# A change to a kernel

A Trainium2 kernel in Tile for eight cores. Each change is traced through the code before it is run; then its result is given, and at the end why.

## The inputs

From the reference program:

~~~python
kernel_name = 'mk_prb_d2_jaxref_r8_fef1eb'
~~~

The reference program's inputs, by name, type and shape, before any split over the cores:

~~~text
L0_attn_x: bfloat16 [4, 1024, 128]
L0_attn_log_A_real: bfloat16 [128, 64]
L0_attn_A_imag: bfloat16 [128, 64]
L0_attn_C_re: bfloat16 [128, 64]
L0_attn_C_im: bfloat16 [128, 64]
L0_attn_log_dt: bfloat16 [128]
L0_attn_D: bfloat16 [128]
L0_attn_ln_w: bfloat16 [128]
L0_attn_ln_b: bfloat16 [128]
L0_ffn_Wg: bfloat16 [8, 128]
L0_ffn_W1: bfloat16 [8, 341, 128]
L0_ffn_W2: bfloat16 [8, 341, 128]
L0_ffn_W3: bfloat16 [8, 128, 341]
L1_attn_W_query: bfloat16 [128, 128]
L1_attn_W_key: bfloat16 [128, 128]
L1_attn_W_value: bfloat16 [128, 128]
L1_ffn_Wg: bfloat16 [128, 8]
L1_ffn_bg: bfloat16 [8]
L1_ffn_Wt: bfloat16 [128, 1]
L1_ffn_bt: bfloat16 [1]
L1_ffn_W1: bfloat16 [8, 128, 512]
L1_ffn_b1: bfloat16 [8, 512]
L1_ffn_W2: bfloat16 [8, 512, 128]
L1_ffn_b2: bfloat16 [8, 128]
~~~

## The kernel

This version passes the check below. Parts that the changes do not touch are left out, as marked.

~~~python
import math
import concourse.bass as bass
from concourse import mybir
from concourse.masks import make_identity
BF = mybir.dt.bfloat16
F32 = mybir.dt.float32
ACTF = mybir.ActivationFunctionType
ALU = mybir.AluOpType
AX = mybir.AxisListType
ET = mybir.EngineType
GROUPS = [list(range(8))]
CORES = ("core_a", "core_b", "hbm")
MAGIC = 12582912.0
TWO_PI = 2.0 * math.pi
# ... lines 15 to 17 left out
GELU_SET = "gelu_apprx_tanh_and_others"
EXP_SET = "exp_and_others"
LNEXP_SET = "natural_log_exp_and_others"
def input_shard_spec():
    return {
# ... lines 23 to 27 left out
        "L0_attn_log_dt": (CORES,),
        "L0_ffn_W1": (CORES, None, None),
        "L0_ffn_W2": (CORES, None, None),
        "L0_ffn_W3": (CORES, None, None),
    }
def bc(ap, axis, n):
    ap = ap.unsqueeze(axis)
    shape = list(ap.shape)
    shape[axis] = n
    return ap.broadcast_to(shape)
def kernel(tc, ins, outs):
    nc = tc.nc
    ins = {k: v[tuple(slice(None) for _ in v.shape)] for k, v in ins.items()}
    with (
        tc.sbuf_pool(name="sb", bufs=1) as sb,
        tc.sbuf_pool(name="wk", bufs=3) as wk,
# ... lines 44 to 49 left out
    ):
        body(tc, nc, ins, outs, sb, wk, dr, ps1, ps2, pacc, pmisc)
def body(tc, nc, ins, outs, sb, wk, dr, ps1, ps2, pacc, pmisc):
    V, S, G, T = nc.vector, nc.scalar, nc.gpsimd, nc.tensor
    def view(t, shape):
        n = 1
        for s in shape[1:]:
            n *= s
        ap = t[0 : shape[0], 0:n]
        if len(shape) == 3:
            ap = ap.rearrange("p (a b) -> p a b", a=shape[1])
        elif len(shape) == 4:
            ap = ap.rearrange("p (a b c) -> p a b c", a=shape[1], b=shape[2])
        return ap
    def bank(pool, tag, shape, dtype=F32):
        t = pool.tile([128, 512 if dtype == F32 else 1024], dtype, name=tag, tag=tag)
        return view(t, shape)
    def misc(shape, dtype=F32):
        return bank(pmisc, "misc", shape, dtype)
    def h1b(shape=(128, 512), dtype=F32):
        return bank(ps1, "h1", shape, dtype)
    def h2b(shape=(128, 512), dtype=F32):
        return bank(ps2, "h2", shape, dtype)
    def accb(shape=(128, 512), dtype=F32):
        return bank(pacc, "acc", shape, dtype)
    SPD, ACD = nc.sync.dma_start, nc.scalar.dma_start
    x = sb.tile([128, 4, 128], BF, name="x")
    prmA_n = sb.tile([24, 128], BF, name="prmA_n")
    prmB_n = sb.tile([16, 128], BF, name="prmB_n")
    ldt = sb.tile([8, 2], BF, name="ldt")
    w12a = sb.tile([128, 2, 2, 128], BF, name="w12a")
    w12c = sb.tile([128, 2, 128], BF, name="w12c")
    w3n = sb.tile([128, 384], BF, name="w3n")
    wg0 = sb.tile([8, 128], BF, name="wg0")
# ... lines 84 to 100 stand in the diff
    lnw = sb.tile([128, 128], BF, name="lnw")
    lnb = sb.tile([128, 128], BF, name="lnb")
    for t, nme in ((dB, "L0_attn_D"), (lnw, "L0_attn_ln_w"), (lnb, "L0_attn_ln_b")):
        SPD(out=t[:], in_=ins[nme].partition_broadcast(128))
    wqkv = sb.tile([128, 3, 128], BF, name="wqkv")
    for i, nme in enumerate(["L1_attn_W_query", "L1_attn_W_key", "L1_attn_W_value"]):
        SPD(out=wqkv[:, i], in_=ins[nme][:, :])
    b1n = sb.tile([32, 128], BF, name="b1n")
    SPD(out=b1n[:], in_=ins["L1_ffn_b1"].rearrange("e (c f) -> (e c) f", f=128))
    b2n = sb.tile([8, 128], BF, name="b2n")
    SPD(out=b2n[:], in_=ins["L1_ffn_b2"][:, :])
    wgt = sb.tile([128, 9], BF, name="wgt")
    SPD(out=wgt[:, 0:8], in_=ins["L1_ffn_Wg"][:, :])
    SPD(out=wgt[:, 8:9], in_=ins["L1_ffn_Wt"][:, :])
# ... lines 115 to 131 stand in the diff
    G.memset(flip[:], 0.0)
    G.affine_select(
        out=flip[:], in_=flip[:], compare_op=ALU.not_equal, fill=1.0, base=-127, pattern=[[1, 128]], channel_multiplier=1
# ... lines 135 to 149 stand in the diff
    xc = sb.tile([128, 8, 64], BF, name="xc")
    ys = sb.tile([128, 8, 64], BF, name="ys")
    yc = sb.tile([128, 8, 64], BF, name="yc")
    xsend = sb.tile([128, 512], BF, name="xsend")
    xall = sb.tile([128, 8, 512], BF, name="xall")
    xo = [sb.tile([128, 128], BF, name=f"xo{t}") for t in range(4)]
    og = [sb.tile([128, 8, 128], BF, name=f"og{t}") for t in range(4)]
    AG = "R p f -> S p R f"
    A2A = "R p S f -> S p R f"
    shared = [w[:] for w in wall] + [xc[:], yc[:], xall[:]] + [o[:] for o in og]
    with tc.collective(replica_groups=GROUPS, shared_outs=shared, sems=10) as cc:
        def gather(slot, dst, src):
            n = cc.remote_dma_broadcast_einops(dst, src, remote_sem=cc.sems[slot], repeat=AG)
            cc.wait_inc(cc.sems[slot], n, acquire=[dst])
        def a2a(slot, dst, src):
            n = cc.remote_dma_broadcast_einops(dst, src, remote_sem=cc.sems[slot], rearrange=A2A)
            cc.wait_inc(cc.sems[slot], n, acquire=[dst])
        st0 = sb.tile([128, 4, 6], F32, name="st0")
        mv = sb.tile([128, 4, 2], F32, name="mv")
        for t in range(4):
            V.bn_stats(st0[:, t], x[:, t])
        for t in range(4):
            V.bn_aggr(mv[:, t], st0[:, t])
        lgv = sb.tile([128, 4], F32, name="lgv")
        rstd = sb.tile([128, 4], F32, name="rstd")
        S.activation(lgv[:], mv[:, :, 1], ACTF.Ln, bias=eps[:])
        S.activation(rstd[:], lgv[:], ACTF.Exp, scale=-0.5)
# ... lines 177 to 182 stand in the diff
            for i in range(2):
                if c < 2:
                    T.transpose(pw[:, i * n : i * n + k], w12a[:, i, c], ident[:])
                else:
                    T.transpose(pw[:, i * n : i * n + n], w12c[0:n, i], ident[0:n, 0:n])
            T.transpose(pw[:, 2 * n : 2 * n + 128], w3n[:, c * 128 : (c + 1) * 128], ident[:])
            return pw[:, 0 : 2 * n + 128]
        pw0 = wchunk(0)
        S.copy(wch[0][:], pw0)
# ... lines 192 to 230 stand in the diff
            cnt[0] += 1
            return sm[:, cnt[0] - 1]
        def vtt(a, b, op):
            o = small()
            V.tensor_tensor(o, a, b, op)
            return o
        def gtt(a, b, op):
            o = small()
            G.tensor_tensor(o, a, b, op)
            return o
        def gts(a, s1, op0, s2=None, op1=None):
            o = small()
            if s2 is None:
                G.tensor_scalar(o, a, s1, None, op0)
            else:
                G.tensor_scalar(o, a, s1, s2, op0, op1)
            return o
        alpha = vtt(av, dtv, ALU.mult)
        wt = small()
# ... lines 250 to 255 stand in the diff
        V.tensor_tensor(lg[:], bc(sE[:], 1, 4), bc(mv[:, :, 0], 2, 8), ALU.mult)
        V.tensor_tensor(lg[:], pl[:, 0:4], lg[:], ALU.subtract)
        m8 = sb.tile([128, 4, 8], F32, name="m8")
        for t in range(4):
            V.max(m8[:, t], lg[:, t])
        msum = sb.tile([128, 4], F32, name="msum")
# ... lines 262 to 285 stand in the diff
        ks2 = sb.tile([128, 2, 8], F32, name="ks2")
        ab2 = sb.tile([128, 2, 8], F32, name="ab2")
        sn2 = sb.tile([128, 2, 8], F32, name="sn2")
        cs2 = sb.tile([128, 2, 8], F32, name="cs2")
        ra = sb.tile([128, 8, 128], F32, name="ra")
# ... lines 291 to 369 stand in the diff
            S.activation(ra[:], rr[:], ACTF.Abs)
        def bg_sin():
            S.activation(sint[:], rr[:], ACTF.Sin, scale=TWO_PI)
        def bg_cos():
            S.activation(cost[:], ra[:], ACTF.Sin, scale=-TWO_PI, bias=halfpi[:])
        def bg_vt(ri):
            V.tensor_tensor(vt[:, :, ri], mag[:], (cost, sint)[ri][:], ALU.mult)
        def bg_et(half):
            pe = misc([128, 8, 128], BF)
            for i in range(8):
                p, ri = half * 4 + i // 2, i % 2
                T.transpose(pe[:, i], vt[:, p, ri], ident[:])
            S.copy(et[:, half * 4 : half * 4 + 4].rearrange("p a b m -> p (a b) m"), pe)
        def bg_k():
            pk = misc([16, 128])
            for p in range(8):
                for ri in range(2):
                    o = p * 32 + ri * 16
                    T.matmul(pk, wkm[:, o : o + 16], vt[:, p, ri], start=(p == 0 and ri == 0), stop=(p == 7 and ri == 1))
            V.tensor_copy(krev[:, 127:255], pk)
            SPD(out=kd[:], in_=krev[:])
            kap = kd[:]
            SPD(out=hank[:], in_=bass.AP(kap.tensor, kap.offset, [[1, 128], [256, 16], [1, 128]]))
        xcv = xc[:].rearrange("p r (t h) -> p (r t) h", h=16)
        def bg_stage1():
            pS = misc([128, 2, 8, 32])
            for p in range(8):
                for hh in range(2):
                    for ri in range(2):
                        T.matmul(
                            pS[hh * 64 : hh * 64 + 64, ri, p],
                            et[:, p, ri, hh * 64 : hh * 64 + 64],
                            xcv[:, :, 2 * p + hh],
                            start=True,
                            stop=True,
                        )
            t1 = sb.tile([128, 2, 8, 32], F32, name="t1")
            t2 = sb.tile([128, 2, 8, 32], F32, name="t2")
            spv = sp[:].rearrange("p a (b c) j -> p a b (c j)", c=4)
            for ri in range(2):
                V.tensor_tensor(t1[:, ri], pS[:, ri], bc(d["pr"], 2, 32), ALU.mult)
                V.tensor_tensor(t2[:, ri], pS[:, ri], bc(d["pi"], 2, 32), ALU.mult)
            V.tensor_tensor(spv[:, 0], t1[:, 0], t2[:, 1], ALU.subtract)
            V.scalar_tensor_tensor(
                spv[:, 1].rearrange("p a b -> p (a b)"),
                t1[:, 1].rearrange("p a b -> p (a b)"),
                -1.0,
                t2[:, 0].rearrange("p a b -> p (a b)"),
# ... lines 418 to 434 stand in the diff
                S.copy(hb[sl, hh].rearrange("p a b c -> p (a b c)"), hs[sl, 0:2].rearrange("p a c j -> p (a c j)"))
        def bg_stage3():
            pY = misc([128, 16, 32])
            for h in range(16):
                p, hh = h // 2, h % 2
                T.matmul(pY[:, h], hank[:, h], xcv[:, :, h], start=True, stop=False)
                T.matmul(pY[:, h], vt[:, p, 0], hb[:, hh, 0, p], start=False, stop=False)
                T.matmul(pY[:, h], vt[:, p, 1], hb[:, hh, 1, p], start=False, stop=True)
            S.copy(ys[:].rearrange("p s (t h) -> p (s t) h", h=16), pY.rearrange("p h c -> p c h"))
            a2a(4, yc[:], ys[:])
        xd = sb.tile([128, 4, 128], F32, name="xd")
        xb = sb.tile([128, 4, 128], F32, name="xb")
        r = sb.tile([128, 4, 128], F32, name="r")
        def bg_xd():
            G.tensor_tensor(xd[:], xn[:], bc(dB[:], 1, 4), ALU.mult)
            G.tensor_tensor(xd[:], xd[:], xn[:], ALU.add)
            G.tensor_tensor(xb[:], x[:], bc(lnb[:], 1, 4), ALU.add)
        def stats(src, name):
            st = sb.tile([128, 4, 6], F32, name=name + "_st")
            m = sb.tile([128, 4, 2], F32, name=name + "_mv")
            ve = sb.tile([128, 4], F32, name=name + "_ve")
            rs = sb.tile([128, 4], F32, name=name + "_rs")
            for t in range(4):
                V.bn_stats(st[:, t], src[:, t])
            for t in range(4):
                V.bn_aggr(m[:, t], st[:, t])
            V.tensor_scalar(ve[:], m[:, :, 1], 1e-5, None, ALU.add)
            G.tensor_tensor(rs[:], ve[:], mhalf[:], ALU.pow)
            return m, rs
        def bg_r1():
            V.tensor_tensor(
                r[:].rearrange("p t (r h) -> p t r h", r=8),
                yc[:].rearrange("p r (t h) -> p t r h", t=4),
                xd[:].rearrange("p t (r h) -> p t r h", r=8),
                ALU.add,
            )
            d["lnr"] = stats(r, "lnr")
        def bg_r2():
            m, rs = d["lnr"]
            for t in range(4):
                V.tensor_scalar(r[:, t], r[:, t], m[:, t, 0:1], rs[:, t : t + 1], ALU.subtract, ALU.mult)
            G.tensor_tensor(r[:], r[:], bc(lnw[:], 1, 4), ALU.mult)
            G.tensor_tensor(xb[:], r[:], xb[:], ALU.add)
        w1b = sb.tile([128, 8, 512], BF, name="w1b")
        w2b = sb.tile([128, 8, 4, 128], BF, name="w2b")
        def bg_loads():
            SPD(out=w1b[:], in_=ins["L1_ffn_W1"].rearrange("e d f -> d e f"))
            SPD(
                out=w2b[:].rearrange("p e c d -> p (e c) d"),
                in_=ins["L1_ffn_W2"].rearrange("e (c f) d -> f (e c) d", f=128),
            )
        b1T = sb.tile([128, 32], F32, name="b1T")
# ... lines 487 to 493 stand in the diff
            T.transpose(pq[:, 0:32], b1n[:], ident[0:32, 0:32])
            for i in range(2):
# ... lines 496 to 503 stand in the diff
            T.matmul(pm[:, 128:256], cm[:], wqkv[:, 2], start=True, stop=True)
            V.tensor_copy(mt0[:], pm[:, 0:1])
            V.tensor_scalar(mt[:], pm[:, 0:128], mt0[:], None, ALU.subtract)
# ... lines 507 to 520 stand in the diff
        pend = []
        def w3_step(e, c, hid):
            n = CH[c]
            for t in range(4):
                T.matmul(
                    po[:, t],
                    hid[0:n, t * 128 : (t + 1) * 128],
                    wall[c][0:n, e, 2 * CS[c] : 2 * CS[c] + 128],
                    start=(e == 0 and c == 0 and t == 0),
                    stop=(e == 7 and c == 2 and t == 3),
                    skip_group_check=True,
                )
        def moe0_step(s):
            c, e = s // 8, s % 8
            n = CH[c]
            p1 = h1b()
            p2 = h2b()
            T.matmul(p1[0:n], wall[c][:, e, 0:n], xnT[:], start=True, stop=True)
            T.matmul(p2[0:n], wall[c][:, e, CS[c] : CS[c] + n], xg[e][:], start=True, stop=True)
# ... lines 540 to 546 stand in the diff
            else:
                V.tensor_tensor(hid[0:n], sl_[0:n], p2[0:n], ALU.mult)
            pend.append((e, c, hid))
# ... lines 550 to 573 stand in the diff
            moe0_step(s)
            if s + 2 < 8:
                make_xg(s + 2)
            for f in BG0.get(s, ()):
# ... lines 578 to 593 stand in the diff
        G.memset(xsend[0:1, :], 1.0)
        gather(5, xall[:], xsend[:])
        gl = sb.tile([128, 4, 9], F32, name="gl")
        gm = sb.tile([128, 4], F32, name="gm")
        ge = sb.tile([128, 4, 8], F32, name="ge")
        gd = sb.tile([128, 4, 8], F32, name="gd")
        th1 = sb.tile([128, 4], F32, name="th1")
        g1s = sb.tile([128, 4], F32, name="g1s")
        w1s = sb.tile([128, 4], F32, name="w1s")
        w1z = sb.tile([128, 4], F32, name="w1z")
        wv = sb.tile([128, 4, 8], F32, name="wv")
        wvb = sb.tile([128, 4, 8], BF, name="wvb")
        wT = sb.tile([8, 512], BF, name="wT")
        acc = sb.tile([128, 4, 128], F32, name="acc1")
        def f_gate1():
            pl1 = misc([128, 4, 9])
            for t in range(4):
                T.matmul(pl1[:, t], xn1T[:, t * 128 : (t + 1) * 128], wgt[:], start=True, stop=False)
                T.matmul(pl1[:, t], ones[0:1, :], bgt[:], start=False, stop=True)
            V.tensor_copy(gl[:], pl1)
            V.tensor_reduce(gm[:], gl[:, :, 0:8], AX.X, ALU.max)
            V.tensor_tensor(ge[:], gl[:, :, 0:8], bc(gm[:], 2, 8), ALU.subtract)
        def f_gate2():
            S.activation(ge[:], ge[:], ACTF.Tanh, scale=0.5)
            S.activation(th1[:], gl[:, :, 8], ACTF.Tanh, scale=0.5)
            V.tensor_scalar(gd[:], ge[:], -1.0, 1.0, ALU.mult, ALU.add)
            V.reciprocal(gd[:], gd[:])
            V.scalar_tensor_tensor(ge[:], ge[:], 1.0, gd[:], ALU.add, ALU.mult)
            V.tensor_scalar(th1[:], th1[:], 0.0625, 0.0625, ALU.mult, ALU.add)
            V.tensor_reduce(g1s[:], ge[:], AX.X, ALU.add)
            V.reciprocal(g1s[:], g1s[:])
            V.tensor_tensor(ge[:], ge[:], bc(g1s[:], 2, 8), ALU.mult)
            V.tensor_tensor(ge[:], ge[:], bc(th1[:], 2, 8), ALU.subtract)
            V.tensor_scalar(ge[:], ge[:], 0.0, None, ALU.max)
            V.tensor_reduce(w1s[:], ge[:], AX.X, ALU.add)
            V.tensor_scalar(w1z[:], w1s[:], 0.0, None, ALU.is_equal)
            V.tensor_tensor(w1s[:], w1s[:], w1z[:], ALU.add)
            V.reciprocal(w1s[:], w1s[:])
            V.tensor_tensor(wv[:], ge[:], bc(w1s[:], 2, 8), ALU.mult)
            G.tensor_copy(wvb[:], wv[:])
        def f_b2a():
            pwT = misc([8, 512], BF)
            for t in range(4):
                T.transpose(pwT[:, t * 128 : (t + 1) * 128], wvb[:, t], ident[:])
            V.tensor_copy(wT[:], pwT)
        def f_b2b():
            pb2 = misc([128, 4, 128])
            for t in range(4):
                T.matmul(pb2[:, t], wT[:, t * 128 : (t + 1) * 128], b2n[:], start=True, stop=True)
            V.tensor_tensor(acc[:], acc[:], pb2, ALU.add)
# ... lines 644 to 649 left out
        def f_kt():
            pk_ = misc([128, 512])
            T.matmul(pk_, mt[:], xn1T[:], start=True, stop=True)
            V.tensor_copy(kT[:], pk_)
        def xsl(s, lo, hi):
            return xpair[:, bass.ds(base, 1), s, lo:hi].rearrange("p a b -> p (a b)")
        def f_v(s):
            pv = misc([128, 4, 128])
            for i in range(4):
                T.matmul(pv[:, i], xsl(s, i * 128, i * 128 + 128), wv0[:], start=True, stop=True)
            V.tensor_copy(vv[:, s * 4 : s * 4 + 4, 0:128], pv)
        def f_max(t, s):
            ps = misc([128, 512])
            T.matmul(ps, kT[:, t * 128 : (t + 1) * 128], xsl(s, 0, 512), start=True, stop=True)
            V.tensor_reduce(mx[:, t, s : s + 1], ps, AX.X, ALU.max)
        def f_m1():
            V.tensor_tensor(mxn[:], mx[:, :, 0], mx[:, :, 1], ALU.max)
            V.tensor_scalar(mxb[:], mxn[:], -1.0, None, ALU.mult)
        def f_m2():
            pmx = misc([1, 512], BF)
            for t in range(4):
                T.transpose(pmx[:, t * 128 : (t + 1) * 128], mxb[:, t : t + 1], ident[:])
            V.tensor_copy(kT[0:1, :], pmx)
        def w2_step(e, c, hh, eo):
            for t in range(4):
                T.matmul(
                    eo[:, t], hh[:, t * 128 : (t + 1) * 128], w2b[:, e, c], start=(c == 0 and t == 0), stop=(c == 3 and t == 3),
                    skip_group_check=True,
                )
            if c == 3:
                for t in range(4):
                    V.scalar_tensor_tensor(
                        acc[:, t], eo[:, t], wv[:, t, e : e + 1], (x1 if e == 0 else acc)[:, t], ALU.mult, ALU.add
                    )
        BG1 = {
# ... lines 685 to 699 stand in the diff
            if c == 0:
                eos[e] = h1b((128, 4, 128))
            ph = h2b()
            T.matmul(ph, w1b[:, e, c * 128 : (c + 1) * 128], xn1T[:], start=True, stop=True)
            hh = wk.tile([128, 512], BF, name="hh")
            S.activation(hh[:], ph, ACTF.Gelu_apprx_tanh, bias=b1T[:, s : s + 1])
            pend.append((e, c, hh, eos[e]))
            if len(pend) > 2:
                w2_step(*pend.pop(0))
            for f in BG1.get(s, ()):
                f()
        S.preload_act_table_set(EXP_SET)
        def st(t, s):
            ps = h2b([128, 4, 128])
            for i in range(4):
                T.matmul(
                    ps[:, i], xsl(s, i * 128, i * 128 + 128), kT[:, t * 128 : (t + 1) * 128], start=True, stop=True
                )
            pT = wk.tile([128, 4, 128], BF, name="pT", bufs=4)
            S.activation(pT[:], ps, ACTF.Exp, scale=1.0 / math.sqrt(128.0))
            return pT
        rden = sb.tile([128, 4], F32, name="rden")
        outv = outs[0].rearrange("b (h t p) d -> t p (b h) d", h=2, t=4)
        def finish(t, pTs):
            pv = misc([128, 129])
            for i in range(8):
                T.matmul(pv, pTs[i // 4][:, i % 4], vv[:, i, 0:129], start=(i == 0), stop=(i == 7))
            V.reciprocal(rden[:, t : t + 1], pv[:, 128:129])
            V.scalar_tensor_tensor(xo[t][:], pv[:, 0:128], rden[:, t : t + 1], acc[:, t], ALU.mult, ALU.add)
            gather(6 + t, og[t][:], xo[t][:])
            SPD(out=outv[t], in_=og[t][:])
        first = [st(0, 0), st(0, 1)]
# ... lines 732 to 739 left out
~~~

## The check

Each version is built for the chip and then run in the instruction-level simulator with its race detector on. The run must end, and the outputs must be finite and agree with the reference within bounds. A version can fail by a data race, a semaphore race, a deadlock, NaN or inf, wrong values, a read of memory that it has not written, or a refusal by the build. The simulator fills memory that was never written with NaN and refuses most reads of bytes that still belong to an earlier tile. Tile gives a tile its slot at its first write; tiles of one tag take their slots in the order in which the code first writes them, while other ready work may be reordered; a deadlock over slots is found when the kernel is built. The race detector takes semaphore waits and drains, with what follows from them, as order. Queue order serves between TensorE's matmuls and transposes, except in the row-tile case below; on another engine it does not order a compute instruction's write after an earlier compute instruction's read, whatever the distance. It also counts as data races, when nothing orders them, two engines on one PSUM bank and 32-partition quadrant, reads included; two matmuls from different row tiles of one tiling mode into one bank and quadrant; and two Pool instructions in which different Q7 cores both read or both write the same 16 partitions, the cores being counted from each operand's start partition. A wait on an engine's compute instruction covers its earlier compute instructions. Most reads of SBUF or PSUM bytes last written under another tensor's name are refused, padding included.

## Change 1, to the kernel above

~~~diff
--- before.py
+++ after.py
@@ -84,17 +84,22 @@
     def row(nme):
         return ins["L0_attn_" + nme].flatten().rearrange("(p q) -> p q", p=8)
     S.preload_act_table_set(LNEXP_SET)
+    dummy = sb.tile([128, 512], BF, name="dummy")
+    ones = sb.tile([128, 128], BF, name="ones")
+    V.memset(dummy[:], 0.0)
+    V.memset(ones[:], 1.0)
     V.memset(w12c[64:128], 0.0)
+    V.memset(w3n[:, 341:384], 0.0)
     SPD(out=x[:], in_=ins["L0_attn_x"][0].rearrange("(t p) d -> p t d", p=128))
-    for i, nme in enumerate(["L0_ffn_W1", "L0_ffn_W2"]):
-        SPD(out=w12a[:, i], in_=ins[nme][0, 0:256, :].rearrange("(c p) d -> p c d", p=128))
+    SPD(out=ldt[:], in_=ins["L0_attn_log_dt"].rearrange("(p q) -> p q", p=8))
+    SPD(out=w12a[:, 0], in_=ins["L0_ffn_W1"][0, 0:256, :].rearrange("(c p) d -> p c d", p=128))
+    ACD(out=prmA_n[8:16, :], in_=row("log_A_real"))
+    ACD(out=w12a[:, 1], in_=ins["L0_ffn_W2"][0, 0:256, :].rearrange("(c p) d -> p c d", p=128))
+    ACD(out=wg0[:], in_=ins["L0_ffn_Wg"][:, :])
     SPD(out=w3n[:, 0:341], in_=ins["L0_ffn_W3"][0])
-    for i, nme in enumerate(["L0_ffn_W1", "L0_ffn_W2"]):
-        SPD(out=w12c[0:85, i], in_=ins[nme][0, 256:341, :])
-    ACD(out=prmA_n[8:16, :], in_=row("log_A_real"))
-    ACD(out=ldt[:], in_=ins["L0_attn_log_dt"].rearrange("(p q) -> p q", p=8))
-    ACD(out=prmA_n[16:24, :], in_=row("A_imag"))
-    SPD(out=wg0[:], in_=ins["L0_ffn_Wg"][:, :])
+    G.dma_start(out=prmA_n[16:24, :], in_=row("A_imag"))
+    SPD(out=w12c[0:85, 0], in_=ins["L0_ffn_W1"][0, 256:341, :])
+    SPD(out=w12c[0:85, 1], in_=ins["L0_ffn_W2"][0, 256:341, :])
     SPD(out=prmB_n[0:8, :], in_=row("C_re"))
     SPD(out=prmB_n[8:16, :], in_=row("C_im"))
     dB = sb.tile([128, 128], BF, name="dB")
@@ -115,17 +120,12 @@
     bgt = sb.tile([1, 9], BF, name="bgt")
     SPD(out=bgt[:, 0:8], in_=ins["L1_ffn_bg"].unsqueeze(0))
     SPD(out=bgt[:, 8:9], in_=ins["L1_ffn_bt"].unsqueeze(0))
-    dummy = sb.tile([128, 512], BF, name="dummy")
-    ones = sb.tile([128, 128], BF, name="ones")
-    V.memset(dummy[:], 0.0)
-    V.memset(ones[:], 1.0)
     eps = sb.tile([128, 1], F32, name="eps")
     V.memset(eps[:], 1e-5)
     halfpi = sb.tile([128, 1], F32, name="halfpi")
     V.memset(halfpi[:], math.pi / 2)
     mhalf = sb.tile([128, 4], F32, name="mhalf")
     V.memset(mhalf[:], -0.5)
-    V.memset(w3n[:, 341:384], 0.0)
     ident = sb.tile([128, 128], BF, name="ident")
     make_identity(nc, ident[:])
     flip = sb.tile([128, 128], BF, name="flip")
@@ -135,15 +135,23 @@
     )
     iota_f = sb.tile([128, 128], F32, name="iota_f")
     G.iota(iota_f[:], [[1, 128]], base=0, channel_multiplier=0, allow_small_or_imprecise_dtypes=True)
-    hident = sb.tile([128, 128], BF, name="hident")
-    G.tensor_scalar(hident[:], ident[:], 0.5, None, ALU.mult)
     vv = sb.tile([128, 8, 132], BF, name="vv")
+    cm = sb.tile([128, 128], BF, name="cm")
+    wkm = sb.tile([128, 256], BF, name="wkm")
+    krev = sb.tile([16, 256], BF, name="krev")
+    hs = sb.tile([128, 4, 32, 8], F32, name="hs")
+    hb = sb.tile([128, 2, 2, 8, 32], BF, name="hb")
     G.memset(vv[:, :, 128:129], 1.0)
+    G.tensor_copy(cm[:], ident[:])
+    G.tensor_scalar(cm[0:1, :], ident[0:1, :], 1.0, None, ALU.subtract)
+    G.memset(wkm[:], 0.0)
+    G.memset(krev[:], 0.0)
+    G.memset(hs[:, :, :, 0], 0.0)
     pwarm = accb()
-    def warm(n):
+    def warm(n, dst=None):
         for _ in range(n):
-            T.matmul(pwarm, ones[:], dummy[:], start=True, stop=True)
-    warm(7)
+            T.matmul(pwarm if dst is None else dst, ones[:], dummy[:], start=True, stop=True)
+    warm(5)
     wch = [sb.tile([128, 2 * CS[c] + 128], BF, name=f"wch{c}") for c in range(3)]
     wall = [sb.tile([128, 8, 2 * CS[c] + 128], BF, name=f"wall{c}") for c in range(3)]
     xs = sb.tile([128, 8, 4, 16], BF, name="xs")
@@ -177,6 +185,9 @@
         px = misc([128, 512], BF)
         for t in range(4):
             T.transpose(px[:, t * 128 : (t + 1) * 128], x[:, t], ident[:])
+        V.tensor_copy(prmA_n[0:8, :].rearrange("p (a b) -> p a b", a=2), bc(ldt[:], 2, 64))
+        pA = h1b([128, 1024], BF)
+        T.transpose(pA[:, 0:24], prmA_n[:], ident[0:24, 0:24])
         def wchunk(c):
             n, k = CS[c], CH[c]
             pw = h2b([128, 1024], BF)
@@ -192,39 +203,32 @@
         gather(0, wall[0][:], wch[0][:])
         xT = sb.tile([128, 512], BF, name="xT")
         V.tensor_copy(xT[:], px)
-        V.tensor_copy(prmA_n[0:8, :].rearrange("p (a b) -> p a b", a=2), bc(ldt[:], 2, 64))
+        prmA = sb.tile([128, 24], F32, name="prmA")
+        V.tensor_copy(prmA[:], pA[:, 0:24])
         xn = sb.tile([128, 4, 128], BF, name="xn")
         for t in range(4):
             V.tensor_scalar(xn[:, t], x[:, t], mv[:, t, 0:1], rstd[:, t : t + 1], ALU.subtract, ALU.mult)
-        pA = h1b([128, 1024], BF)
-        T.transpose(pA[:, 0:24], prmA_n[:], ident[0:24, 0:24])
-        T.transpose(pA[:, 32:40], wg0[:], ident[0:8, 0:8])
-        pw1 = wchunk(1)
-        pxs = misc([128, 4, 128])
-        T.matmul(pxs.rearrange("p a b -> p (a b)"), flip[:], xn[:].rearrange("p a b -> p (a b)"), start=True, stop=True)
-        pxn = h1b([128, 1024], BF)
-        for t in range(4):
-            T.transpose(pxn[:, t * 128 : (t + 1) * 128], xn[:, t], ident[:])
-        prmA = sb.tile([128, 40], F32, name="prmA")
-        V.tensor_copy(prmA[:, 0:24], pA[:, 0:24])
-        wgT = sb.tile([128, 8], BF, name="wgT")
-        V.tensor_copy(wgT[:], pA[:, 32:40])
         adt = sb.tile([128, 2, 8], F32, name="adt")
         S.activation(adt[:].rearrange("p a b -> p (a b)"), prmA[:, 0:16], ACTF.Exp)
         dtv, av, aim = adt[:, 0], adt[:, 1], prmA[:, 16:24]
-        V.tensor_copy(xs[:].rearrange("p s t h -> p t s h"), pxs.rearrange("p t (s h) -> p t s h", s=8))
-        S.copy(wch[1][:], pw1)
-        xnT = sb.tile([128, 512], BF, name="xnT")
-        S.copy(xnT[:], pxn[:, 0:512])
-        a2a(1, xc[:], xs[:].rearrange("p s t h -> p s (t h)"))
-        gather(2, wall[1][:], wch[1][:])
-        pl = misc([128, 5, 8])
+        pg = h1b([128, 1024], BF)
+        T.transpose(pg[:, 0:8], wg0[:], ident[0:8, 0:8])
+        wgT = sb.tile([128, 8], BF, name="wgT")
+        pw1 = wchunk(1)
+        pxn = misc([128, 1024], BF)
+        for t in range(4):
+            T.transpose(pxn[:, t * 128 : (t + 1) * 128], xn[:, t], ident[:])
+        pxs = misc([128, 4, 128])
+        T.matmul(pxs.rearrange("p a b -> p (a b)"), flip[:], xn[:].rearrange("p a b -> p (a b)"), start=True, stop=True)
+        pl = h1b([128, 5, 8])
         for t in range(4):
             T.matmul(pl[:, t], xT[:, t * 128 : (t + 1) * 128], wgT[:], start=True, stop=True)
         T.matmul(pl[:, 4], ones[:], wgT[:], start=True, stop=True)
         pw2 = wchunk(2)
         pB = h1b([128, 1024], BF)
         T.transpose(pB[:, 0:16], prmB_n[:], ident[0:16, 0:16])
+        warm(4)
+        S.copy(wch[1][:], pw1)
         sm = sb.tile([128, 80, 8], F32, name="sm")
         cnt = [0]
         def small():
@@ -250,6 +254,13 @@
         V.scalar_tensor_tensor(wt, aim, 1.0 / TWO_PI, dtv, ALU.mult, ALU.mult)
         nalpha = small()
         V.tensor_scalar(nalpha, alpha, -1.0, None, ALU.mult)
+        rr = sb.tile([128, 8, 128], F32, name="rr")
+        kk = sb.tile([128, 8, 128], F32, name="kk")
+        uu = sb.tile([128, 8, 128], F32, name="uu")
+        G.tensor_tensor(uu[:], bc(iota_f[:], 1, 8), bc(wt, 2, 128), ALU.mult)
+        xnT = sb.tile([128, 512], BF, name="xnT")
+        V.tensor_copy(xnT[:], pxn[:, 0:512])
+        V.tensor_copy(wgT[:], pg[:, 0:8])
         lg = sb.tile([128, 4, 8], F32, name="lg")
         sE = sb.tile([128, 8], F32, name="sE")
         V.tensor_copy(sE[:], pl[:, 4])
@@ -262,24 +273,28 @@
         msk = sb.tile([128, 4, 8], F32, name="msk")
         ed = sb.tile([128, 4, 8], F32, name="ed")
         V.tensor_tensor(msum[:], m8[:, :, 0], m8[:, :, 1], ALU.add)
-        V.scalar_tensor_tensor(ed[:], bc(msum[:], 2, 8), -0.5, lg[:], ALU.mult, ALU.add)
+        V.tensor_tensor(msk[:], lg[:], m8[:, :, 1:2].broadcast_to([128, 4, 8]), ALU.is_ge)
+        V.scalar_tensor_tensor(ed[:], lg[:], -2.0, bc(msum[:], 2, 8), ALU.mult, ALU.add)
         V.tensor_tensor(ed[:], ed[:], bc(rstd[:], 2, 8), ALU.mult)
-        V.tensor_tensor(msk[:], lg[:], m8[:, :, 1:2].broadcast_to([128, 4, 8]), ALU.is_ge)
+        V.tensor_copy(xs[:].rearrange("p s t h -> p t s h"), pxs.rearrange("p t (s h) -> p t s h", s=8))
+        a2a(1, xc[:], xs[:].rearrange("p s t h -> p s (t h)"))
+        V.tensor_scalar(kk[:], uu[:], MAGIC, MAGIC, ALU.add, ALU.subtract)
+        gather(2, wall[1][:], wch[1][:])
         mag = sb.tile([128, 8, 128], BF, name="mag")
         for p in range(8):
             S.activation(mag[:, p], iota_f[:], ACTF.Exp, scale=nalpha[:, p : p + 1])
+            if p == 5:
+                S.activation(ed[:], ed[:], ACTF.Exp)
         m128 = small()
         S.activation(m128, nalpha, ACTF.Exp, scale=128.0)
+        mag1 = small()
+        S.activation(mag1, nalpha, ACTF.Exp)
         S.preload_act_table_set(SILU_SET)
-        S.activation(ed[:], ed[:], ACTF.Tanh)
-        S.copy(wch[2][:], pw2)
         gate = sb.tile([128, 4, 8], BF, name="gate")
-        V.scalar_tensor_tensor(gate[:], ed[:], 1.0, msk[:], ALU.add, ALU.mult)
-        kk = sb.tile([128, 8, 128], F32, name="kk")
-        rr = sb.tile([128, 8, 128], F32, name="rr")
-        for p in range(8):
-            G.tensor_scalar(kk[:, p], iota_f[:], wt[:, p : p + 1], MAGIC, ALU.mult, ALU.add)
-        G.tensor_scalar(kk[:], kk[:], MAGIC, None, ALU.subtract)
+        V.tensor_scalar(ed[:], ed[:], 1.0, None, ALU.add)
+        V.reciprocal(ed[:], ed[:])
+        V.tensor_tensor(gate[:], ed[:], msk[:], ALU.mult)
+        G.tensor_tensor(rr[:, 4:8], uu[:, 4:8], kk[:, 4:8], ALU.subtract)
         gather(3, wall[2][:], wch[2][:])
         prmB = sb.tile([128, 16], F32, name="prmB")
         rs2 = sb.tile([128, 2, 8], F32, name="rs2")
@@ -291,79 +306,81 @@
         sint = sb.tile([128, 8, 128], BF, name="sint")
         cost = sb.tile([128, 8, 128], BF, name="cost")
         vt = sb.tile([128, 8, 2, 128], BF, name="vt")
-        wkm = sb.tile([128, 256], BF, name="wkm")
-        krev = sb.tile([16, 256], BF, name="krev")
         kd = dr.tile([16, 256], BF, name="kd")
         hank = sb.tile([128, 16, 128], BF, name="hank")
         et = sb.tile([128, 8, 2, 128], BF, name="et")
-        hb = sb.tile([128, 2, 2, 8, 32], BF, name="hb")
         sp = sb.tile([128, 2, 32, 8], F32, name="sp")
-        hs = sb.tile([128, 4, 32, 8], F32, name="hs")
-        coef = sb.tile([128, 2, 2, 8, 4], F32, name="coef")
+        coef = sb.tile([128, 2, 2, 32], F32, name="coef")
         d = {}
+        aa2 = sb.tile([128, 2, 8], F32, name="aa2")
+        pq2 = sb.tile([128, 16, 2, 8], F32, name="pq2")
         def bg_small_angles():
             V.tensor_copy(prmB[:], pB[:, 0:16])
-            G.tensor_copy(rs2[:, 0], wt)
-            G.tensor_scalar(rs2[:, 1], wt, 128.0, None, ALU.mult)
-            G.tensor_scalar(ks2[:], rs2[:], MAGIC, MAGIC, ALU.add, ALU.subtract)
-            G.tensor_tensor(rs2[:], rs2[:], ks2[:], ALU.subtract)
-            G.memset(wkm[:], 0.0)
-            G.memset(krev[:], 0.0)
-            G.memset(hs[:, :, :, 0], 0.0)
+            V.tensor_copy(rs2[:, 0], wt)
+            V.tensor_scalar(rs2[:, 1], wt, 128.0, None, ALU.mult)
+            V.tensor_scalar(ks2[:], rs2[:], MAGIC, MAGIC, ALU.add, ALU.subtract)
+            V.tensor_tensor(rs2[:], rs2[:], ks2[:], ALU.subtract)
+            V.scalar_tensor_tensor(ab2[:], rs2[:], -1.0, rs2[:], ALU.mult, ALU.max)
+            d["aa"] = vtt(av, av, ALU.mult)
+            bb = vtt(aim, aim, ALU.mult)
+            d["aa"] = vtt(d["aa"], bb, ALU.add)
+            d["rab"] = small()
+            V.reciprocal(d["rab"], d["aa"])
         def bg_small_trig():
-            V.scalar_tensor_tensor(ab2[:], rs2[:], -1.0, rs2[:], ALU.mult, ALU.max)
+            d["sh"] = small()
+            d["th"] = small()
+            S.activation(d["th"], alpha, ACTF.Tanh, scale=-0.5)
             S.activation(sn2[:], rs2[:], ACTF.Sin, scale=TWO_PI)
             S.activation(cs2[:], ab2[:], ACTF.Sin, scale=-TWO_PI, bias=halfpi[:])
-            d["sh"] = small()
             S.activation(d["sh"], rs2[:, 0], ACTF.Sin, scale=math.pi)
-            d["th"] = small()
-            S.activation(d["th"], alpha, ACTF.Tanh, scale=-0.5)
-        def bg_rr(p0, p1):
-            for p in range(p0, p1):
-                V.scalar_tensor_tensor(rr[:, p], iota_f[:], wt[:, p : p + 1], kk[:, p], ALU.mult, ALU.subtract)
+        def bg_rr():
+            V.tensor_tensor(rr[:, 0:4], uu[:, 0:4], kk[:, 0:4], ALU.subtract)
+        def bg_den():
+            d["rden1"] = small()
+            V.tensor_scalar(d["rden1"], d["th"], -1.0, 1.0, ALU.mult, ALU.add)
+            V.reciprocal(d["rden1"], d["rden1"])
         def bg_algebra():
             cre, cim = prmB[:, 0:8], prmB[:, 8:16]
-            sh, th = d["sh"], d["th"]
-            den1 = gts(th, -1.0, ALU.mult, 1.0, ALU.add)
-            rden1 = small()
-            V.reciprocal(rden1, den1)
-            aa = gtt(av, av, ALU.mult)
-            bb = gtt(aim, aim, ALU.mult)
-            aa = gtt(aa, bb, ALU.add)
-            rab = small()
-            V.reciprocal(rab, aa)
-            em1 = gtt(th, rden1, ALU.mult)
-            em1 = gts(em1, 2.0, ALU.mult)
-            mag1 = gts(em1, 1.0, ALU.add)
-            sh2 = gtt(sh, sh, ALU.mult)
-            sh2 = gts(sh2, 2.0, ALU.mult)
-            nr = gtt(em1, cs2[:, 0], ALU.mult)
-            nr = gtt(nr, sh2, ALU.subtract)
-            ni = gtt(mag1, sn2[:, 0], ALU.mult)
-            e1r = gts(nr, 1.0, ALU.add)
-            q0 = gtt(ni, aim, ALU.mult)
-            q1 = gtt(nr, av, ALU.mult)
-            qr = gtt(gtt(q0, q1, ALU.subtract), rab, ALU.mult)
-            q0 = gtt(nr, aim, ALU.mult)
-            q1 = gtt(ni, av, ALU.mult)
-            qin = gtt(gtt(q0, q1, ALU.add), rab, ALU.mult)
-            c0 = gtt(cre, qr, ALU.mult)
-            c1 = gtt(cim, qin, ALU.mult)
-            ctr = gts(gtt(c0, c1, ALU.add), 2.0, ALU.mult)
-            c0 = gtt(cre, qin, ALU.mult)
-            c1 = gtt(cim, qr, ALU.mult)
-            ctin2 = gts(gtt(c0, c1, ALU.subtract), 2.0, ALU.mult)
-            for hh in range(2):
-                sl = slice(hh * 64, hh * 64 + 64)
-                G.tensor_copy(wkm[sl, hh : 256 : 34], ctr[sl])
-                G.tensor_copy(wkm[sl, 16 + hh : 256 : 34], ctin2[sl])
-            d["pr"] = gtt(gtt(ctr, e1r, ALU.mult), gtt(ctin2, ni, ALU.mult), ALU.add)
-            d["pi"] = gtt(gtt(ctr, ni, ALU.mult), gtt(ctin2, e1r, ALU.mult), ALU.subtract)
+            sh, th, rab = d["sh"], d["th"], d["rab"]
+            k = [0]
+            def pair(a, b, op):
+                o = pq2[:, k[0]]
+                k[0] += 1
+                G.tensor_tensor(o, a, b, op)
+                return o
+            def cross(v, re, im):
+                return pair(v, bc(re, 1, 2), ALU.mult), pair(v[:, ::-1], bc(im, 1, 2), ALU.mult)
+            em1 = gts(gtt(th, d["rden1"], ALU.mult), 2.0, ALU.mult)
+            sh2 = gts(gtt(sh, sh, ALU.mult), 2.0, ALU.mult)
+            n = pq2[:, 15]
+            e1 = pq2[:, 14]
+            G.tensor_tensor(n[:, 0], gtt(em1, cs2[:, 0], ALU.mult), sh2, ALU.subtract)
+            G.tensor_tensor(n[:, 1], mag1, sn2[:, 0], ALU.mult)
+            G.tensor_scalar(e1[:, 0], n[:, 0], 1.0, None, ALU.add)
+            G.tensor_copy(e1[:, 1], n[:, 1])
+            t1, t2 = cross(n, av, aim)
+            q = pq2[:, 13]
+            G.tensor_tensor(q[:, 0], t2[:, 0], t1[:, 0], ALU.subtract)
+            G.tensor_tensor(q[:, 1], t2[:, 1], t1[:, 1], ALU.add)
+            q = pair(q, bc(rab, 1, 2), ALU.mult)
+            t1, t2 = cross(q, cre, cim)
+            c = pq2[:, 12]
+            G.tensor_tensor(c[:, 0], t1[:, 0], t2[:, 0], ALU.add)
+            G.tensor_tensor(c[:, 1], t1[:, 1], t2[:, 1], ALU.subtract)
+            c = pair(c, c, ALU.add)
+            t1, t2 = pair(e1, bc(c[:, 0], 1, 2), ALU.mult), pair(e1[:, ::-1], bc(c[:, 1], 1, 2), ALU.mult)
+            d["pr"] = gtt(t1[:, 0], t2[:, 0], ALU.add)
+            d["pi"] = gtt(t1[:, 1], t2[:, 1], ALU.subtract)
             rre = gtt(m128, cs2[:, 1], ALU.mult)
             rim = gtt(m128, sn2[:, 1], ALU.mult)
             nrim = gts(rim, -1.0, ALU.mult)
-            for i, s in enumerate((rre, rre, rim, nrim)):
-                G.tensor_copy(coef[:, i // 2, i % 2], bc(s, 2, 4))
+            cf = coef[:].rearrange("p k a (b c) -> p k a b c", c=4)
+            for i, v in enumerate((rre, rre, rim, nrim)):
+                G.tensor_copy(cf[:, i // 2, i % 2], bc(v, 2, 4))
+            for hh in range(2):
+                sl = slice(hh * 64, hh * 64 + 64)
+                G.tensor_copy(wkm[sl, hh : 256 : 34], c[sl, 0])
+                G.tensor_copy(wkm[sl, 16 + hh : 256 : 34], c[sl, 1])
             G.memset(hb[64:128, 0], 0.0)
             G.memset(hb[0:64, 1], 0.0)
         def bg_abs():
@@ -418,17 +435,17 @@
                 ALU.mult,
                 ALU.subtract,
             )
-        def bg_scan():
-            hv = hs[:].rearrange("p (u a) c j -> p u a c j", u=2)
-            G.tensor_copy(hv[:, :, :, :, 1], bc(sp[:, :, :, 0], 1, 2))
-            cf = coef[:].rearrange("p k a b c -> p k a (b c)")
-            for j in range(1, 7):
-                pd = wk.tile([128, 2, 2, 32], F32, name="pd")
-                sd = wk.tile([128, 2, 32], F32, name="sd")
-                for k in range(2):
-                    G.tensor_tensor(pd[:, k], hs[:, k : k + 2, :, j], cf[:, k], ALU.mult)
-                G.tensor_tensor(sd[:], pd[:, 0], pd[:, 1], ALU.add)
-                G.tensor_tensor(hv[:, :, :, :, j + 1], bc(sd[:], 1, 2), bc(sp[:, :, :, j], 1, 2), ALU.add)
+        hv = hs[:].rearrange("p (u a) c j -> p u a c j", u=2)
+        def bg_scan(j):
+            if j == 0:
+                V.tensor_copy(hv[:, :, :, :, 1], bc(sp[:, :, :, 0], 1, 2))
+                return
+            pd = wk.tile([128, 2, 2, 32], F32, name="pd")
+            sd = wk.tile([128, 2, 32], F32, name="sd")
+            for k in range(2):
+                V.tensor_tensor(pd[:, k], hs[:, k : k + 2, :, j], coef[:, k], ALU.mult)
+            V.tensor_tensor(sd[:], pd[:, 0], pd[:, 1], ALU.add)
+            V.tensor_tensor(hv[:, :, :, :, j + 1], bc(sd[:], 1, 2), bc(sp[:, :, :, j], 1, 2), ALU.add)
         def bg_hb():
             for hh in range(2):
                 sl = slice(hh * 64, hh * 64 + 64)
@@ -487,7 +504,6 @@
         wqk = sb.tile([128, 2, 128], BF, name="wqk")
         mt = sb.tile([128, 128], BF, name="mt")
         mt0 = sb.tile([128, 1], F32, name="mt0")
-        cm = sb.tile([128, 128], BF, name="cm")
         wv0 = sb.tile([128, 128], BF, name="wv0")
         def bg_prep1():
             pq = misc([128, 1024], BF)
@@ -496,8 +512,6 @@
                 T.transpose(pq[:, 128 + i * 128 : 256 + i * 128], wqkv[:, i], ident[:])
             V.tensor_copy(b1T[:], pq[:, 0:32])
             S.copy(wqk[:].rearrange("p a b -> p (a b)"), pq[:, 128:384])
-            G.tensor_copy(cm[:], ident[:])
-            G.tensor_scalar(cm[0:1, :], ident[0:1, :], 1.0, None, ALU.subtract)
         def bg_prep2():
             pm = misc([128, 256])
             T.matmul(pm[:, 0:128], wqk[:, 1], wqk[:, 0], start=True, stop=True)
@@ -507,14 +521,10 @@
             V.tensor_copy(wv0[:], pm[:, 128:256])
         xg = [sb.tile([128, 512], BF, name=f"xg{e}") for e in range(8)]
         def make_xg(e):
-            pgb = misc([128, 512])
-            for t in range(4):
-                T.matmul(
-                    pgb[:, t * 128 : (t + 1) * 128],
-                    gate[:, t, e : e + 1].broadcast_to([128, 128]),
-                    hident[:],
-                    start=True,
-                    stop=True,
+            pgb = misc([128, 512], BF)
+            for t in range(4):
+                T.transpose(
+                    pgb[:, t * 128 : (t + 1) * 128], gate[:, t, e : e + 1].broadcast_to([128, 128]), ident[:]
                 )
             V.tensor_tensor(xg[e][:], xnT[:], pgb, ALU.mult)
         po = accb([128, 4, 128])
@@ -540,7 +550,7 @@
             sl_ = wk.tile([128, 512], BF, name="sl_")
             S.activation(sl_[0:n], p1[0:n], ACTF.Silu)
             hid = wk.tile([128, 512], BF, name="hid")
-            if c == 0 or s % 2 == 0:
+            if s % 2 == 0:
                 h2 = wk.tile([128, 512], BF, name="h2s")
                 S.copy(h2[0:n], p2[0:n])
                 V.tensor_tensor(hid[0:n], sl_[0:n], h2[0:n], ALU.mult)
@@ -550,24 +560,28 @@
             if len(pend) > 2:
                 w3_step(*pend.pop(0))
         BG0 = {
-            0: [bg_small_angles, lambda: bg_rr(0, 2), bg_loads],
-            1: [lambda: bg_rr(2, 4), bg_xd, bg_small_trig],
-            2: [lambda: bg_rr(4, 6), bg_algebra],
-            3: [lambda: bg_rr(6, 8)],
-            4: [bg_abs, bg_sin],
-            5: [bg_cos, lambda: bg_vt(1)],
-            6: [lambda: bg_vt(0)],
-            7: [lambda: bg_et(0)],
-            8: [lambda: bg_et(1)],
-            9: [bg_stage1],
-            10: [bg_k, bg_scan],
-            11: [bg_prep1],
-            13: [bg_prep2],
-            16: [bg_hb],
-            17: [bg_stage3],
-            20: [bg_r1],
+            0: [bg_den, bg_loads, bg_sin],
+            1: [bg_cos, lambda: bg_vt(1)],
+            2: [bg_algebra, lambda: bg_vt(0)],
+            4: [lambda: bg_et(0)],
+            5: [lambda: bg_et(1)],
+            6: [bg_stage1],
+            7: [lambda: bg_scan(0)],
+            10: [bg_xd],
+            14: [bg_hb, bg_k],
+            16: [bg_stage3],
+            17: [bg_prep1],
+            18: [bg_prep2],
+            19: [bg_r1],
             21: [bg_r2],
         }
+        for j in range(1, 7):
+            BG0.setdefault(7 + j, []).insert(0, lambda j=j: bg_scan(j))
+        bg_small_angles()
+        bg_rr()
+        S.copy(wch[2][:], pw2)
+        bg_small_trig()
+        bg_abs()
         make_xg(0)
         make_xg(1)
         for s in range(24):
@@ -578,16 +592,30 @@
                 f()
         while pend:
             w3_step(*pend.pop(0))
-        S.preload_act_table_set(GELU_SET)
+        S.preload_act_table_set(LNEXP_SET)
+        pw_ = h1b()
+        warm(10, pw_)
         x1 = sb.tile([128, 4, 128], F32, name="x1")
-        for t in range(4):
-            V.tensor_tensor(x1[:, t], po[:, t], xb[:, t], ALU.add)
-        m1, rs1 = stats(x1, "ln1")
+        st1 = sb.tile([128, 4, 6], F32, name="st1")
+        m1 = sb.tile([128, 4, 2], F32, name="m1")
+        lg1 = sb.tile([128, 4], F32, name="lg1")
+        rs1 = sb.tile([128, 4], F32, name="rs1")
         xn1 = sb.tile([128, 4, 128], BF, name="xn1")
         px1 = misc([128, 512], BF)
+        for g in range(2):
+            for t in range(2 * g, 2 * g + 2):
+                V.tensor_tensor(x1[:, t], po[:, t], xb[:, t], ALU.add)
+            for t in range(2 * g, 2 * g + 2):
+                V.bn_stats(st1[:, t], x1[:, t])
+            for t in range(2 * g, 2 * g + 2):
+                V.bn_aggr(m1[:, t], st1[:, t])
+            S.activation(lg1[:, 2 * g : 2 * g + 2], m1[:, 2 * g : 2 * g + 2, 1], ACTF.Ln, bias=eps[:])
+            S.activation(rs1[:, 2 * g : 2 * g + 2], lg1[:, 2 * g : 2 * g + 2], ACTF.Exp, scale=-0.5)
+        S.preload_act_table_set(GELU_SET)
         for t in range(4):
             V.tensor_scalar(xn1[:, t], x1[:, t], m1[:, t, 0:1], rs1[:, t : t + 1], ALU.subtract, ALU.mult)
             T.transpose(px1[:, t * 128 : (t + 1) * 128], xn1[:, t], ident[:])
+        warm(2, pw_)
         xn1T = sb.tile([128, 512], BF, name="xn1T")
         V.tensor_copy(xn1T[:], px1)
         G.tensor_copy(xsend[:], xn1T[:])
@@ -685,15 +713,15 @@
             1: [f_gate1],
             2: [f_gate2],
             3: [f_kt],
-            9: [f_b2a],
-            10: [lambda: f_v(0)],
-            11: [lambda: f_v(1)],
-            12: [f_b2b],
-            22: [f_m1],
-            23: [f_m2],
+            8: [lambda: f_v(0)],
+            9: [lambda: f_v(1)],
+            10: [f_b2a],
+            11: [f_b2b],
+            28: [f_m1],
+            29: [f_m2],
         }
         for i in range(8):
-            BG1.setdefault(13 + i, []).append(lambda i=i: f_max(i // 2, i % 2))
+            BG1.setdefault(13 + 2 * i, []).append(lambda i=i: f_max(i // 2, i % 2))
         eos = {}
         for s in range(32):
             e, c = s // 4, s % 4
~~~

### Trace

1. The hunks in order.
- Hunk 1 (84): moves the `dummy`, `ones` and `w3n[:, 341:384]` memsets to the front, respreads the loads over the SP, ACT and Pool queues, and gives `prmA_n[16:24]` to `G.dma_start`.
- Hunk 2 (115): drops the old places of those memsets.
- Hunk 3 (135): drops `hident`, moves `cm`, `wkm`, `krev`, `hs` and `hb` up with Pool fills, and gives `warm` a `dst`.
- Hunk 4 (177): moves the `ldt` copy into `prmA_n[0:8]` up, and makes `pA` (tag `h1`) with its transpose earlier.
- Hunk 5 (192): splits `wg0`'s transpose into `pg` (tag `h1`), reorders `pw1`, `pxn`, `pxs`, `pl` and `pB`, removes the `wgT` copy from `pA`, and adds `warm(4)`.
- Hunk 6 (250): adds `rr`, `kk` and `uu`, the `xnT` copy and a new `wgT` copy from `pg`.
- Hunk 7 (262): turns the gate from Tanh to Exp and reciprocal, moves `a2a(1)` and `gather(2)`, and removes `S.copy(wch[2][:], pw2)` from in front of `gather(3)`.
- Hunk 8 (291): rewrites the small algebra over `pq2` pairs; `coef` becomes `[128, 2, 2, 32]`.
- Hunks 9 to 11 (418, 487, 496): the scan goes to VectorE, one step per call; `cm` is no longer built late.
- Hunk 12 (507): `make_xg` uses PE transposes into a BF bank.
- Hunks 13 and 14 (540, 550): which steps copy `p2`, a new `BG0`, and helper calls with `S.copy(wch[2][:], pw2)` before the loop.
- Hunks 15 and 16 (578, 685): `ln1` through Ln and Exp, `warm` into `pw_`, a new `BG1`.

2. Hunks 1 and 2. Does a moved memset miss its DMA? `w3n[:, 341:384]` and `w3n[:, 0:341]` are disjoint columns. `V.memset(w12c[64:128], 0.0)` still comes before the loads of `w12c[0:85, i]`, whose overlap on rows 64 to 84 is a tracked write after write. `prmA_n` rows 0-7 come from `ldt`, 8-15 and 16-23 from DMA; all 24 are written before `T.transpose(pA[:, 0:24], prmA_n[:], ...)`. This closes.

3. Hunk 3. `ident` is built before `G.tensor_copy(cm[:], ident[:])`. `hs[:, :, :, 0]` is zeroed here, and columns 1 to 7 are written by the scan. `hb` is only allocated here; its memsets stay in `bg_algebra`. `hident` has no remaining reader, since `make_xg` now uses `ident`.

4. Hunk 5, in the order the code issues it. `T.transpose(pg[:, 0:8], wg0[:], ident[0:8, 0:8])` writes `pg`. `wgT = sb.tile([128, 8], BF, name="wgT")` only names a tile. Then come `pw1`, `pxn`, `pxs`, and `pl = h1b([128, 5, 8])` with

`T.matmul(pl[:, t], xT[:, t * 128 : (t + 1) * 128], wgT[:], start=True, stop=True)`

for t = 0, 1, 2, 3, and `T.matmul(pl[:, 4], ones[:], wgT[:], ...)`. Question: who wrote `wgT`'s 128 x 8 BF bytes before the first of these five reads?

The old writer, `V.tensor_copy(wgT[:], pA[:, 32:40])`, is a removed line. The new one, `V.tensor_copy(wgT[:], pg[:, 0:8])`, stands in hunk 6, after `pw2`, `pB`, `warm(4)`, the `sm` helpers, `alpha`, `wt`, `nalpha` and `uu`. The hunk covers old lines 192 to 230 whole, and the text up to hunk 6 is printed, so no unseen line writes `wgT` in between.

5. Could scheduling mend this? Dependences follow the order in which instructions are traced. A read traced before the only write gets no read-after-write edge; the later copy gets a write-after-read edge against the five matmuls, which holds it behind them. So t = 0, a middle t = 2 and the `ones` product all take `wgT` unwritten. `wgT` is a single-tile tag in `sb` and gets its slot at its first write, so at the read its bytes hold nothing written under its name. The suspicion follows through to a failure: a read of memory not written.

6. The effect of the read, were it to run: `pl` feeds `sE`, `lg`, the top-2 mask, `gate`, `xg` and `po`. NaN fill would spread, but the read itself comes first.

7. Hunk 7, same question for `wch[2]`. `gather(3, wall[2][:], wch[2][:])` is kept in place, straight after `G.tensor_tensor(rr[:, 4:8], ...)`. The copy that preceded it is removed, and `S.copy(wch[2][:], pw2)` now stands after `BG0`, between `bg_rr()` and `bg_small_trig()`. No other printed line writes `wch[2]`. The remote broadcast therefore also reads an unwritten tile. By contrast, `S.copy(wch[1][:], pw1)` precedes `gather(2, ...)`, and `xs` is copied before `a2a(1, ...)`; both close.

8. Gate arithmetic. `ed` = (m1 + m2 - 2 lg) rstd, then 1/(1 + exp(ed)) times `msk`. For the top entry this is sigmoid of (m1 - m2) rstd, the two-way softmax; the former (tanh + 1) times 0.5 in `hident` equals it. `make_xg` transposes a column broadcast to [128, 128], so each row of the result holds gate by token. Values agree.

9. Hunk 8. `rr[:, 0:4]` is written by VectorE and `rr[:, 4:8]` by Pool, both before `bg_abs`. `pq2` slots: `cross(n)` 0 and 1, `q` 2, `cross(q)` 3 and 4, `c` 5, then 6 and 7; slots 12 to 15 are the named ones, so none collide. For the cross product, t1 = (nr av, ni av) and t2 = (ni aim, nr aim), giving q0 = ni aim - nr av and q1 = nr aim + ni av, as before. `mag1` is now exp(nalpha) computed on ScalarE, equal to the former em1 + 1. `bg_den` in step 0 comes before `bg_algebra` in step 2, so `d["rden1"]` is set.

10. Scan and schedule. `bg_scan(0)` at step 7 and `bg_scan(1)` to `bg_scan(6)` at steps 8 to 13 follow `bg_stage1` at 6 and `bg_algebra` at 2. `bg_hb` at 14 follows the last trip, which writes column 7. `bg_k` at 14 fills `hank` before `bg_stage3` at 16. `bg_xd` at 10 precedes `bg_r1` at 19 and `bg_r2` at 21.

11. Tail. `stats` is still used by `bg_r1`. `x1`, `st1`, `m1`, `lg1` and `rs1` are written per pair of t before each use. `pw_` is only written. `f_max` runs at steps 13 to 27 by twos, before `f_m1` at 28. `f_b2b` at 11 follows the first `acc` writes, since expert 0's c = 3 is popped at step 5. The slot counts of the PSUM pools are in left-out lines, so slot pressure is not judged.

12. Weighing. Two faults of one kind were found, and neither depends on a schedule: `wgT` is read by the `pl` matmuls before its only write, and `wch[2]` is sent by `gather(3)` before its only write. The `wgT` read is issued first. NaN values would be a consequence of it, and a stop at build time would be the same fault met earlier. The forecast is a failure by a read of memory that was never written.

Verdict before the run: it reads memory that it has not written, or goes out of bounds (chance of passing: 3 in 100).

### Result

The version read memory that it had not written, or went out of bounds.

~~~text
concourse.bass_interp.WorkerFailure: Worker process crashed during simulation: 1 (exit code 1), 2 (exit code 1), 3 (exit code 1), 4 (exit code 1), 5 (exit code 1), 6 (exit code 1), 7 (exit code 1), 8 (exit code 1)
Worker 1 raised RuntimeError: Attempt to read data for sbuf tensor wgT_264 (id: 64) accessed memory that's uninitialized
(The other workers' errors are in this exception's `raised`, and on stderr.)
~~~

## Trying a fix

Steps 4 and 5 found it: the uninitialized `wgT_264` of the message is `wgT`, read by the `pl` matmuls before its copy from `pg`. Step 7 names the same slip for `wch[2]` at `gather(3, ...)`. Both reads must follow their writers.

~~~diff
--- before.py
+++ after.py
@@ -215,4 +215,5 @@
         T.transpose(pg[:, 0:8], wg0[:], ident[0:8, 0:8])
         wgT = sb.tile([128, 8], BF, name="wgT")
+        V.tensor_copy(wgT[:], pg[:, 0:8])
         pw1 = wchunk(1)
         pxn = misc([128, 1024], BF)
@@ -261,5 +262,4 @@
         xnT = sb.tile([128, 512], BF, name="xnT")
         V.tensor_copy(xnT[:], pxn[:, 0:512])
-        V.tensor_copy(wgT[:], pg[:, 0:8])
         lg = sb.tile([128, 4, 8], F32, name="lg")
         sE = sb.tile([128, 8], F32, name="sE")
@@ -296,5 +296,4 @@
         V.tensor_tensor(gate[:], ed[:], msk[:], ALU.mult)
         G.tensor_tensor(rr[:, 4:8], uu[:, 4:8], kk[:, 4:8], ALU.subtract)
-        gather(3, wall[2][:], wch[2][:])
         prmB = sb.tile([128, 16], F32, name="prmB")
         rs2 = sb.tile([128, 2, 8], F32, name="rs2")
@@ -581,4 +580,5 @@
         bg_rr()
         S.copy(wch[2][:], pw2)
+        gather(3, wall[2][:], wch[2][:])
         bg_small_trig()
         bg_abs()
~~~

The copy of `pg` now precedes all five `pl` matmuls, and its bank is released before `pB` asks for one. `gather(3, ...)` follows the copy of `pw2` and still precedes the first use of `wall[2]` at step 16; the order of the sends is kept. No tile or count is added. What remains is a fault hidden by the first stop, such as a race among the rewritten Pool instructions or a value outside the bounds. Chance of passing: 77 in 100.

The patched version passed the check.

The run confirms that the patched version passes the check; it was not run on a chip. The patch cures both reads and adds no more order than the data need. It gives up the change's late place for the `wgT` copy and starts `gather(3, ...)` later in the code, after `bg_small_angles()` and `bg_rr()`. The message showed only the first fault, so no run tested the gather's hunk alone.

## Why change 1 failed

By the check's rule, bytes must be written before they are read, and Tile draws its dependences in code order: a read coded before the only write depends on no write. Before the change, `V.tensor_copy(wgT[:], pA[:, 32:40])` stood ahead of `pl`, and `S.copy(wch[2][:], pw2)` ahead of its gather.

A chip would be harmed too (not run): the matmuls would take whatever those bytes held before, so `lg`, `msk` and `gate` could not be relied on.

The trace in hindsight. The deciding steps that hold are 4 and 5 for the `pl` reads and 7 for the send of `wch[2]`. Step 12 put the `wgT` read first, as the run did. The second fault was never reached by the message; it rests on the code, and the patched version mends it as well. The recount agrees: five matmul reads, `pair` slots 0 to 7 apart from 12 to 15, scan trips at 8 to 13, and `w2_step` for expert 0's c = 3 popped at 5. Step 11 left PSUM slot pressure open because the pool lines are left out; the message comes from the simulation, so the failing version had been built without a deadlock over slots, and the patched version then passed the whole check.

To carry over. When a change splits or moves the write of a tile, such as a copy out of PSUM, find for each such tile its first reader in code order, remote sends included, and check that every byte it reads is still written before it.
